# A change to a kernel

A Trainium2 kernel in Tile for eight cores. Each change is traced through the code before it is run; then its result is given, and at the end why.

## The inputs

From the reference program:

~~~python
kernel_name = 'mk_vit_tower_cls_d1_tok_img768_r4_b87bd7'
~~~

The reference program's inputs, by name, type and shape, before any split over the cores:

~~~text
x: bfloat16 [16, 3, 96, 96]
cls_tok: bfloat16 [1, 1, 192]
L0_tok_W: bfloat16 [3840, 192]
L0_tok_b: bfloat16 [192]
L0_tok_gamma: bfloat16 [192]
L0_tok_beta: bfloat16 [192]
L0_attn_w_qkv: bfloat16 [192, 576]
L0_attn_b_qkv: bfloat16 [576]
L0_attn_w_l: bfloat16 [12, 12]
L0_attn_b_l: bfloat16 [12]
L0_attn_w_w: bfloat16 [12, 12]
L0_attn_b_w: bfloat16 [12]
L0_attn_w_proj: bfloat16 [192, 192]
L0_attn_b_proj: bfloat16 [192]
L0_ffn_router_w: bfloat16 [8, 192]
L0_ffn_w1: bfloat16 [8, 512, 192]
L0_ffn_w2: bfloat16 [8, 192, 512]
~~~

## The kernel

This version passes the check below.

~~~python
from concourse import mybir
from concourse import bass
BF = mybir.dt.bfloat16
F32 = mybir.dt.float32
ALU = mybir.AluOpType
ACT = mybir.ActivationFunctionType
AX = mybir.AxisListType
ENG = mybir.EngineType
SHARD = ("core_a", "core_b", "hbm")
N = 37
T = 74
R = 101
D = 192
SHIFTS = [(0, 0), (-1, -1), (-1, 1), (1, -1), (1, 1)]
GROUPS = [list(range(8))]
def input_shard_spec():
    return {
        "x": (SHARD, None, None, None),
        "L0_ffn_w1": (SHARD, None, None),
        "L0_ffn_w2": (SHARD, None, None),
    }
def kernel(tc, ins, outs):
    nc = tc.nc
    out = outs[0]
    with tc.sbuf_pool(name="sb", bufs=1) as sb, tc.psum_pool(name="ps", bufs=2) as ps, tc.manual_schedule(
        engines={ENG.PE, ENG.Activation, ENG.DVE, ENG.SP, ENG.Pool}
    ):
        def S(shape, dt=BF, name=None):
            return sb.tile(shape, dt, name=name)
        def P(shape, dt, tag, name, bufs=2):
            return ps.tile(shape, dt, name=name, tag=tag, bufs=bufs)
        xs = S([36, 18, 96], name="xs")
        xsrc = ins["x"].rearrange("b c h w -> (b c h w)").rearrange("(p r w) -> p r w", p=36, r=16)
        xrow = ins["x"].rearrange("b c h w -> (b c h) w")
        nc.vector.memset(xs[0:1, 0, :], 0.0)
        nc.vector.memset(xs[32:36, 17, :], 0.0)
        junk = S([128, 512], name="junk")
        nc.vector.memset(junk[:], 0.0)
        nc.scalar.preload_act_table_set("natural_log_exp_and_others")
        ident = S([128, 128], name="ident")
        nc.gpsimd.memset(ident[:], 0.0)
        nc.gpsimd.affine_select(out=ident[:], in_=ident[:], compare_op=ALU.not_equal, fill=1.0, base=0, pattern=[[-1, 128]], channel_multiplier=1)
        XT = S([128, 30, 128], name="XT")
        nc.vector.memset(XT[:, :, 0:1], 0.0)
        nc.vector.memset(XT[:, :, 37:65], 0.0)
        top = xrow[15:575, :].rearrange("(p r) w -> p r w", r=16)[:, 0, :]
        bot = xrow[16:576, :].rearrange("(p r) w -> p r w", r=16)[:, 0, :]
        Wt = S([128, 15, 2, D], name="Wt")
        Wv = ins["L0_tok_W"].rearrange("(n p t) d -> p n t d", p=128, t=2)
        vec = S([1, 4, D], name="vec")
        hw = S([12, 25], name="hw")
        w1n = S([128, 4, D], name="w1n")
        w2n = S([96, 2, 512], name="w2n")
        wq = S([97, 2, 576], name="wq")
        wp = S([97, 2, D], name="wp")
        rwn = S([8, D], name="rwn")
        blt = S([97, 12], name="blt")
        def ld(o, i):
            nc.sync.dma_start(out=o, in_=i)
        def ldW(i):
            ld(Wt[:, 3 * i : 3 * i + 3], Wv[:, 3 * i : 3 * i + 3])
        def row(k):
            return ins[k].rearrange("(o d) -> o d", o=1)
        ld(xs[:, 1:17, :], xsrc)
        ld(xs[1:36, 0, :], top)
        ld(xs[0:35, 17, :], bot)
        ldW(0)
        ldW(1)
        ld(vec[:, 0, :], row("L0_tok_b"))
        ld(vec[:, 1, :], row("L0_tok_gamma"))
        ldW(3)
        ld(vec[:, 2, :], row("L0_tok_beta"))
        ldW(2)
        ld(vec[:, 3, :], ins["cls_tok"].rearrange("a b d -> (a b) d"))
        ld(hw[:, 0:12], ins["L0_attn_w_l"][:, :])
        ldW(4)
        ld(hw[:, 12:24], ins["L0_attn_w_w"].rearrange("g h -> h g"))
        ld(w1n[:], ins["L0_ffn_w1"].rearrange("e (p c) h -> p (e c) h", c=4))
        ld(hw[:, 24:25], ins["L0_attn_b_w"].rearrange("(h o) -> h o", o=1))
        ld(wq[0:96], ins["L0_attn_w_qkv"].rearrange("(j p) c -> p j c", j=2))
        ld(w2n[:], ins["L0_ffn_w2"].rearrange("e (j p) i -> p (e j) i", j=2))
        ld(wp[0:96], ins["L0_attn_w_proj"].rearrange("(j p) c -> p j c", j=2))
        xv = S([36, 3, 6, 18, 16], name="xv")
        nc.gpsimd.memset(xv[:, 0, 5, :, 15:16], 0.0)
        nc.gpsimd.memset(xv[:, 2, 0, :, 0:1], 0.0)
        w1a = S([96, 8, 2, 512], name="w1a")
        w2a = S([128, 8, 4, D], name="w2a")
        cc1 = tc.collective(replica_groups=GROUPS, shared_outs=[w1a[:], w2a[:]], sems=2)
        cc = cc1.__enter__()
        E = S([12, D], name="E")
        nc.gpsimd.memset(E[:], 1.0)
        nc.gpsimd.affine_select(out=E[:], in_=E[:], compare_op=ALU.is_ge, fill=0.0, base=0, pattern=[[1, D]], channel_multiplier=-16)
        nc.gpsimd.affine_select(out=E[:], in_=E[:], compare_op=ALU.is_ge, fill=0.0, base=15, pattern=[[-1, D]], channel_multiplier=16)
        nc.gpsimd.dma_start(out=rwn[:], in_=ins["L0_ffn_router_w"][:, :])
        nc.gpsimd.dma_start(out=blt[96:97, :], in_=ins["L0_attn_b_l"].rearrange("(o g) -> o g", o=1))
        nc.gpsimd.dma_start(out=wq[96:97, 1, :], in_=ins["L0_attn_b_qkv"].rearrange("(o g) -> o g", o=1))
        nc.gpsimd.dma_start(out=wp[96:97, 1, :], in_=ins["L0_attn_b_proj"].rearrange("(o g) -> o g", o=1))
        oh = S([2, R], name="oh")
        nc.gpsimd.memset(oh[:], 1.0)
        nc.gpsimd.affine_select(out=oh[:], in_=oh[:], compare_op=ALU.is_ge, fill=0.0, base=0, pattern=[[1, R]], channel_multiplier=-64)
        nc.gpsimd.affine_select(out=oh[:], in_=oh[:], compare_op=ALU.is_ge, fill=0.0, base=N - 1, pattern=[[-1, R]], channel_multiplier=64)
        vmask = S([R, 128], F32, name="vmask")
        nc.gpsimd.memset(vmask[:], 0.1)
        nc.gpsimd.affine_select(out=vmask[0:64], in_=vmask[0:64], compare_op=ALU.is_ge, fill=0.0, base=N - 1, pattern=[[0, 128]], channel_multiplier=-1)
        acs = S([128, 8, 4, 128], name="acs")
        nc.gpsimd.memset(acs[:, :, :, 37:64], 0.0)
        xT = S([96, 2, 128], name="xT")
        nc.gpsimd.memset(xT[:, :, 37:64], 0.0)
        PT = S([111, 4, 2, 64], name="PT")
        nc.gpsimd.memset(PT[:, :, 0, N:64], 0.0)
        eps = S([128, 1], F32, name="eps")
        nc.vector.memset(eps[:], 1e-5)
        mrow = S([1, R], name="mrow")
        crow = S([1, R], name="crow")
        nc.vector.memset(mrow[:], 1.0)
        nc.vector.memset(crow[:], 0.0)
        nc.vector.memset(mrow[:, 37:64], 0.0)
        for b in range(2):
            nc.vector.memset(mrow[:, b * 64 : b * 64 + 1], 0.0)
            nc.vector.memset(crow[:, b * 64 : b * 64 + 1], 1.0)
        hT = S([97, 2, T], name="hT")
        nc.vector.memset(hT[96:97, :, :], 1.0)
        qT = S([97, 2, T], name="qT")
        nc.vector.memset(qT[96:97], 1.0)
        vsw = S([97, 2, 2], name="vsw")
        nc.vector.memset(vsw[96:97], 1.0)
        msk = S([36, 2], name="msk")
        mi = S([36, 2], F32, name="mi")
        nc.vector.tensor_reduce(out=mi[:, 0:1], in_=ident[0:36, 0:36:6], axis=AX.X, op=ALU.add)
        nc.vector.tensor_reduce(out=mi[:, 1:2], in_=ident[0:36, 5:36:6], axis=AX.X, op=ALU.add)
        nc.vector.tensor_scalar(out=msk[:], in0=mi[:], scalar1=-1.0, scalar2=1.0, op0=ALU.mult, op1=ALU.add)
        pz = P([128, 512], F32, "z", "pz", bufs=1)
        def warm(n):
            for _ in range(n):
                nc.tensor.matmul(pz[:], lhsT=junk[:, 0:128], rhs=junk[:], start=True, stop=True)
        xw = xs[:].rearrange("p r (w j) -> p w r j", j=16)
        nc.vector.tensor_copy(out=xv[:, 1, :, 1:17], in_=xw[:, :, 1:17])
        edge = xs[:, 0:18:17, :]
        nc.vector.tensor_tensor(out=edge, in0=edge, in1=msk[:].unsqueeze(2).to_broadcast([36, 2, 96]), op=ALU.mult)
        nc.vector.tensor_copy(out=xv[:, 0, 0:5], in_=xs[:, :, 1:81].rearrange("p r (w j) -> p w r j", j=16))
        nc.vector.tensor_copy(out=xv[:, 0, 5, :, 0:15], in_=xs[:, :, 81:96])
        nc.vector.tensor_copy(out=xv[:, 2, 1:6], in_=xs[:, :, 15:95].rearrange("p r (w j) -> p w r j", j=16))
        nc.vector.tensor_copy(out=xv[:, 2, 0, :, 1:16], in_=xs[:, :, 0:15])
        identr = ident[0:36, 0:36].rearrange("p (b c h) -> p c b h", b=2, c=3)
        XTv = XT[:].rearrange("p n (b x) -> p n b x", b=2)
        pt = P([R, D], F32, "d", "pt", bufs=1)
        def patch(k, s):
            dy, dx = SHIFTS[s]
            px = P([128, 2, 3, 2, 36], F32, "abcab"[k], "px%d" % s)
            for t in range(2):
                pv_ = px[:, t].rearrange("p c b (h w) -> p c b h w", w=6)
                for pw in range(6):
                    c0 = (1 - dy) * 16 + t
                    src = xv[:, 1 + dx, pw].rearrange("p r j -> p (r j)")
                    nc.tensor.matmul(pv_[:, :, :, :, pw], lhsT=src[:, c0 : c0 + 255 : 2], rhs=identr, start=True, stop=True)
            o = XTv[:, 6 * s : 6 * s + 6, :, 1:37]
            i = px[:].rearrange("p t c b n -> p (t c) b n")
            if s != 2:
                nc.scalar.copy(out=o, in_=i)
            else:
                nc.vector.tensor_copy(out=o, in_=i)
        def tok(s):
            for c in range(3):
                for t in range(2):
                    nc.tensor.matmul(pt[:], lhsT=XT[:, 6 * s + 3 * t + c, 0:R], rhs=Wt[:, 3 * s + c, t], start=(s == 0 and c == 0 and t == 0), stop=False)
        warm(6)
        patch(0, 0)
        warm(1)
        tok(0)
        patch(1, 1)
        patch(2, 3)
        patch(3, 2)
        tok(1)
        patch(4, 4)
        tok(3)
        tok(2)
        tok(4)
        nc.tensor.matmul(pt[:], lhsT=mrow[:], rhs=vec[:, 0], start=False, stop=True)
        G = S([R, D], F32, name="G")
        Bt = S([R, D], F32, name="Bt")
        pg = P([R, 2, D], F32, "c", "pg")
        nc.tensor.matmul(pg[:, 0], lhsT=mrow[:], rhs=vec[:, 1], start=True, stop=True)
        nc.tensor.matmul(pg[:, 1], lhsT=mrow[:], rhs=vec[:, 2], start=True, stop=False)
        nc.tensor.matmul(pg[:, 1], lhsT=crow[:], rhs=vec[:, 3], start=False, stop=True)
        nc.scalar.copy(out=G[:], in_=pg[:, 0])
        nc.scalar.copy(out=Bt[:], in_=pg[:, 1])
        phw = P([96, 2, 32], F32, "a", "phw")
        for j in range(2):
            nc.tensor.matmul(phw[:, j, 0:25], lhsT=E[:, j * 96 : (j + 1) * 96], rhs=hw[:], start=True, stop=True)
        wle = S([96, 2, 12], name="wle")
        wwe = S([96, 2, 13], F32, name="wwe")
        nc.scalar.mul(out=wle[:], in_=phw[:, :, 0:12], mul=0.25)
        nc.scalar.copy(out=wwe[:], in_=phw[:, :, 12:25])
        prw = P([96, 2, 8], BF, "b", "prw")
        for j in range(2):
            nc.tensor.transpose(out=prw[:, j], in_=rwn[:, j * 96 : (j + 1) * 96], identity=ident[0:8, 0:8])
        rwT = S([96, 2, 8], name="rwT")
        nc.scalar.copy(out=rwT[:], in_=prw[:])
        WL = S([96, 2, 12, T], name="WL")
        WW = S([96, 2, 12, T], name="WW")
        nc.vector.tensor_copy(out=WL[:], in_=wle[:].unsqueeze(3).to_broadcast([96, 2, 12, T]))
        nc.gpsimd.tensor_copy(out=WW[:], in_=wwe[:, :, 0:12].unsqueeze(3).to_broadcast([96, 2, 12, T]))
        kp = S([97, 2, 12, T], name="kp")
        nc.gpsimd.tensor_copy(out=kp[96:97, 1], in_=blt[96:97].unsqueeze(2).to_broadcast([1, 12, T]))
        w1m = S([96, 2, 512], name="w1m")
        w2m = S([128, 4, D], name="w2m")
        pw1 = P([96, 2, 512], BF, "a", "pw1")
        for j in range(2):
            for c in range(4):
                nc.tensor.transpose(out=pw1[:, j, c * 128 : (c + 1) * 128], in_=w1n[:, c, j * 96 : (j + 1) * 96], identity=ident[:])
        pw2 = P([128, 4, D], BF, "b", "pw2")
        for c in range(4):
            for j in range(2):
                nc.tensor.transpose(out=pw2[:, c, j * 96 : (j + 1) * 96], in_=w2n[:, j, c::4], identity=ident[0:96, 0:96])
        def w1evac(k):
            nc.scalar.copy(out=w1m[:, k // 2, (k % 2) * 256 : (k % 2) * 256 + 256], in_=pw1[:, k // 2, (k % 2) * 256 : (k % 2) * 256 + 256])
        def w2evac(k):
            nc.scalar.copy(out=w2m[:, k], in_=pw2[:, k])
        def stats(src, nm):
            st6 = S([R, 6], F32, name=nm + "6")
            mv = S([R, 2], F32, name=nm + "mv")
            ln = S([R, 1], F32, name=nm + "ln")
            rs = S([R, 1], F32, name=nm + "rs")
            nc.vector.bn_stats(out=st6[:], in_=src)
            nc.vector.bn_aggr(out=mv[:], in_=st6[:])
            nc.scalar.activation(out=ln[:], in_=mv[:, 1:2], func=ACT.Ln, bias=eps[0:R])
            nc.scalar.activation(out=rs[:], in_=ln[:], func=ACT.Exp, scale=-0.5)
            return mv, rs
        mv, rs = stats(pt[:], "lt")
        w1evac(0)
        w1evac(1)
        h = S([R, D], F32, name="h")
        tg = S([R, D], F32, name="tg")
        nc.vector.scalar_tensor_tensor(out=tg[:], in0=pt[:], scalar=mv[:, 0:1], in1=G[:], op0=ALU.subtract, op1=ALU.mult)
        nc.vector.scalar_tensor_tensor(out=h[:], in0=tg[:], scalar=rs[:], in1=Bt[:], op0=ALU.mult, op1=ALU.add)
        def norm_T(src, nm):
            mv, rs = stats(src, nm)
            z = S([R, D], name=nm + "z")
            nc.vector.tensor_scalar(out=z[:], in0=src, scalar1=mv[:, 0:1], scalar2=None, op0=ALU.subtract)
            dg = S([R, 128], name=nm + "dg")
            nc.vector.tensor_scalar(out=dg[:], in0=ident[0:R, :], scalar1=rs[:], scalar2=None, op0=ALU.mult)
            pT = P([96, 2, 2, N], F32, "d", nm + "pT", bufs=1)
            for j in range(2):
                nc.tensor.matmul(pT[:, j], lhsT=z[:, j * 96 : (j + 1) * 96], rhs=dg[:].rearrange("p (b x) -> p b x", b=2)[:, :, 0:N], start=True, stop=True)
            return pT[:].rearrange("p j b n -> p j (b n)")
        pT = norm_T(h[:], "la")
        w1evac(2)
        w1evac(3)
        for k in range(4):
            w2evac(k)
        r1, r2 = cc.sems
        i1 = cc.remote_dma_broadcast_einops(w1a[:].rearrange("p e j i -> p e (j i)"), w1m[:].rearrange("p j i -> p (j i)"), remote_sem=r1, repeat="R p f -> S p R f")
        i2 = cc.remote_dma_broadcast_einops(w2a[:].rearrange("p e c h -> p e (c h)"), w2m[:].rearrange("p c h -> p (c h)"), remote_sem=r2, repeat="R p f -> S p R f")
        warm(4)
        nc.vector.tensor_copy(out=hT[0:96], in_=pT)
        def proj(psum, c0):
            for j in range(2):
                cs = slice(c0 + j * 96, c0 + j * 96 + 96)
                nc.tensor.matmul(psum[:, j], lhsT=wq[0:96, 0, cs], rhs=hT[0:96, 0], start=True, stop=False)
                nc.tensor.matmul(psum[:, j], lhsT=wq[0:97, 1, cs], rhs=hT[0:97, 1], start=False, stop=True)
        pk = P([96, 2, T], F32, "a", "pk")
        proj(pk, 192)
        pq = P([96, 2, T], F32, "b", "pq")
        proj(pq, 0)
        pv = P([96, 2, T], F32, "c", "pv")
        proj(pv, 384)
        kT = S([96, 2, T], name="kT")
        nc.vector.tensor_copy(out=kT[:], in_=pk[:])
        nc.scalar.copy(out=qT[0:96], in_=pq[:])
        vT = S([96, 2, T], name="vT")
        nc.scalar.copy(out=vT[:], in_=pv[:])
        H6 = [slice(0, 6), slice(6, 12)]
        pS = []
        for g in range(2):
            for j in range(2):
                nc.vector.tensor_tensor(out=kp[0:96, j, H6[g]], in0=kT[:, j].unsqueeze(1).to_broadcast([96, 6, T]), in1=WL[:, j, H6[g]], op=ALU.mult)
            pS_ = P([128, 6, N], F32, "c", "pS%d" % g)
            for b in range(2):
                q0, q1 = (0, 64) if b == 0 else (N, T)
                o = pS_[64 * b : 64 * b + (q1 - q0)]
                nc.tensor.matmul(o, lhsT=qT[0:96, 0, q0:q1], rhs=kp[0:96, 0, H6[g], b * N : b * N + N], start=True, stop=False)
                nc.tensor.matmul(o, lhsT=qT[0:97, 1, q0:q1], rhs=kp[0:97, 1, H6[g], b * N : b * N + N], start=False, stop=True)
            pS.append(pS_)
        vp = S([96, 2, 2, 12, N], name="vp")
        def vscale(eng, j, g0, g1):
            n = g1 - g0
            eng.tensor_tensor(out=vp[:, j, :, g0:g1].rearrange("p b g m -> p g b m"), in0=vT[:, j].rearrange("p (b m) -> p b m", b=2).unsqueeze(1).to_broadcast([96, n, 2, N]), in1=WW[:, j, g0:g1].rearrange("p g (b m) -> p g b m", b=2), op=ALU.mult)
        vscale(nc.gpsimd, 1, 0, 12)
        for g in range(6):
            nc.scalar.mul(out=vp[:, 0, :, g], in_=vT[:, 0].rearrange("p (b m) -> p b m", b=2), mul=wwe[:, 0, g : g + 1])
        mx = S([R, 12], F32, name="mx")
        Sm = S([R, 12, N], F32, name="Sm")
        Pe = S([R, 12, N], name="Pe")
        zs = S([R, 12], F32, name="zs")
        zr = S([R, 12], F32, name="zr")
        Pn = S([R, 12, N], name="Pn")
        for g in range(2):
            nc.vector.tensor_reduce(out=mx[:, H6[g]], in_=pS[g][0:R], axis=AX.X, op=ALU.max)
        for g in range(2):
            nc.vector.tensor_tensor(out=Sm[:, H6[g]], in0=pS[g][0:R], in1=mx[:, H6[g]].unsqueeze(2).to_broadcast([R, 6, N]), op=ALU.subtract)
            nc.scalar.activation(out=Pe[:, H6[g]], in_=Sm[:, H6[g]], func=ACT.Exp)
        vscale(nc.vector, 0, 6, 12)
        vs = S([96, 2, 2], F32, name="vs")
        nc.vector.tensor_reduce(out=vs[:], in_=vT[:].rearrange("p j (b m) -> p j b m", b=2), axis=AX.X, op=ALU.add)
        nc.vector.tensor_tensor(out=vsw[0:96], in0=vs[:], in1=wwe[:, :, 12:13].to_broadcast([96, 2, 2]), op=ALU.mult)
        V2 = S([111, 2, 4, D], name="V2")
        for c2 in range(2):
            for b in range(2):
                pV = P([111, 2, D], F32, "ab"[c2], "pV%d%d" % (b, c2))
                for cc2 in range(2):
                    ch = c2 * 2 + cc2
                    for j in range(2):
                        nc.tensor.matmul(pV[:, cc2], lhsT=vp[:, j, b, ch * 3 : ch * 3 + 3].rearrange("p g m -> p (g m)"), rhs=wp[0:96, j], start=(j == 0), stop=(j == 1))
                nc.scalar.copy(out=V2[:, b, c2 * 2 : c2 * 2 + 2], in_=pV[:])
        pr = P([2, D], F32, "b", "pr")
        nc.tensor.matmul(pr[:], lhsT=vsw[0:96, 0], rhs=wp[0:96, 0], start=True, stop=False)
        nc.tensor.matmul(pr[:], lhsT=vsw[0:97, 1], rhs=wp[0:97, 1], start=False, stop=True)
        rv = S([2, D], name="rv")
        nc.scalar.copy(out=rv[:], in_=pr[:])
        for g in range(2):
            nc.vector.tensor_reduce(out=zs[:, H6[g]], in_=Pe[:, H6[g]], axis=AX.X, op=ALU.add)
        nc.vector.reciprocal(out=zr[:], in_=zs[:])
        for g in range(2):
            nc.vector.tensor_tensor(out=Pn[:, H6[g]], in0=Pe[:, H6[g]], in1=zr[:, H6[g]].unsqueeze(2).to_broadcast([R, 6, N]), op=ALU.mult)
        pPT = P([111, 4, 128], BF, "c", "pPT")
        for ch in range(4):
            nc.tensor.transpose(out=pPT[:, ch, 0:R], in_=Pn[:, ch * 3 : ch * 3 + 3].rearrange("p g m -> p (g m)"), identity=ident[0:R, 0:R])
        po = P([R, D], F32, "d", "po", bufs=1)
        nc.tensor.matmul(po[:], lhsT=oh[:], rhs=rv[:], start=True, stop=False)
        nc.vector.tensor_copy(out=PT[:, :, :, 0:N], in_=pPT[:].rearrange("p c (b x) -> p c b x", b=2)[:, :, :, 0:N])
        for b in range(2):
            for ch in range(4):
                m = 64 if b == 0 else N
                nc.tensor.matmul(po[64 * b : 64 * b + m], lhsT=PT[:, ch, b, 0:m], rhs=V2[:, b, ch], start=False, stop=(ch == 3))
        h2 = S([R, D], F32, name="h2")
        nc.vector.tensor_tensor(out=h2[:], in0=po[:], in1=h[:], op=ALU.add)
        pX = norm_T(h2[:], "lf")
        nc.scalar.preload_act_table_set("silu_and_others")
        xTv = xT[:].rearrange("p j (b x) -> p j b x", b=2)[:, :, :, 0:N]
        nc.vector.tensor_copy(out=xTv, in_=pX.rearrange("p j (b n) -> p j b n", b=2))
        cc.wait_inc(r1, i1, acquire=[w1a[:]])
        cc.wait_inc(r2, i2, acquire=[w2a[:]])
        cc1.__exit__(None, None, None)
        ima = S([128, 8, 8], F32, name="ima")
        cc2 = tc.collective(replica_groups=GROUPS, shared_outs=[ima[:]], sems=1)
        cci = cc2.__enter__()
        pl = P([R, 8], F32, "d", "pl", bufs=1)
        def up(e):
            pu = P([128, 4, T], F32, "ab"[e % 2], "pu%d" % e)
            for c in range(4):
                for j in range(2):
                    nc.tensor.matmul(pu[:, c], lhsT=w1a[:, e, j, c * 128 : (c + 1) * 128], rhs=xTv[:, j], start=(j == 0), stop=(j == 1))
            return pu
        def act(e, pu):
            nc.scalar.activation(out=acs[:, e].rearrange("p c (b x) -> p c b x", b=2)[:, :, :, 0:N], in_=pu[:].rearrange("p c (b n) -> p c b n", b=2), func=ACT.Silu)
        pds = {}
        def down(e):
            if e % 2 == 0:
                pds[e // 2] = P([R, 2, D], F32, "ccab"[e // 2], "pd%d" % e)
            pd = pds[e // 2]
            for c in range(4):
                nc.tensor.matmul(pd[:, e % 2], lhsT=acs[:, e, c, 0:R], rhs=w2a[:, e, c], start=(c == 0), stop=(c == 3))
        for j in range(2):
            nc.tensor.matmul(pl[:], lhsT=xT[:, j, 0:R], rhs=rwT[:, j], start=(j == 0), stop=(j == 1))
        pu0 = up(0)
        pu1 = up(1)
        pu2 = up(2)
        t8 = S([R, 8], F32, name="t8")
        nc.vector.max(out=t8[:], in_=pl[:])
        lg = S([R, 8], F32, name="lg")
        nc.vector.tensor_copy(out=lg[:], in_=pl[:])
        sh = S([R, 8], F32, name="sh")
        nc.vector.tensor_scalar(out=sh[:], in0=lg[:], scalar1=t8[:, 0:1], scalar2=None, op0=ALU.subtract)
        th = S([R, 8], F32, name="th")
        nc.scalar.activation(out=th[:], in_=sh[:], func=ACT.Tanh, scale=0.5)
        act(0, pu0)
        act(1, pu1)
        nc.vector.memset(t8[:, 2:8], 3.0e38)
        rep = S([R, 8], F32, name="rep")
        nc.vector.match_replace(out=rep[:], in_to_replace=t8[:], in_values=lg[:], imm_value=-3.0e38)
        sel = S([R, 8], F32, name="sel")
        dn = S([R, 8], F32, name="dn")
        nc.vector.tensor_scalar(out=dn[:], in0=th[:], scalar1=-1.0, scalar2=1.0, op0=ALU.mult, op1=ALU.add)
        nc.vector.tensor_tensor(out=sel[:], in0=rep[:], in1=lg[:], op=ALU.not_equal)
        nc.vector.reciprocal(out=dn[:], in_=dn[:])
        ex = S([R, 8], F32, name="ex")
        nc.vector.scalar_tensor_tensor(out=ex[:], in0=th[:], scalar=1.0, in1=dn[:], op0=ALU.add, op1=ALU.mult)
        zx = S([R, 1], F32, name="zx")
        nc.vector.tensor_reduce(out=zx[:], in_=ex[:], axis=AX.X, op=ALU.add)
        se = S([R, 8], F32, name="se")
        nc.vector.tensor_tensor(out=se[:], in0=sel[:], in1=ex[:], op=ALU.mult)
        zi = S([R, 1], F32, name="zi")
        nc.vector.reciprocal(out=zi[:], in_=zx[:])
        zib = S([R, 128], F32, name="zib")
        nc.vector.tensor_scalar(out=zib[:], in0=vmask[:], scalar1=zi[:], scalar2=None, op0=ALU.mult)
        act(2, pu2)
        pi = P([128, 8], F32, "d", "pi", bufs=1)
        nc.tensor.matmul(pi[:], lhsT=zib[:], rhs=ex[:], start=True, stop=True)
        im = S([128, 8], F32, name="im")
        nc.vector.tensor_scalar(out=im[:], in0=pi[:], scalar1=0.91 / 8, scalar2=None, op0=ALU.add)
        (ri,) = cci.sems
        ii = cci.remote_dma_broadcast_einops(ima[:], im[:], remote_sem=ri, repeat="R p f -> S p R f")
        cci.wait_inc(ri, ii, acquire=[ima[:]])
        cc2.__exit__(None, None, None)
        fa = S([R, 8, D], name="fa")
        cc3 = tc.collective(replica_groups=GROUPS, shared_outs=[fa[:]], sems=1)
        ccf = cc3.__enter__()
        act(3, up(3))
        down(0)
        act(4, up(4))
        down(1)
        act(5, up(5))
        down(2)
        act(6, up(6))
        down(3)
        act(7, up(7))
        down(4)
        down(5)
        down(6)
        down(7)
        bal = S([R, 8], F32, name="bal")
        nc.vector.tensor_reduce(out=bal[:], in_=ima[0:R].rearrange("p r e -> p e r"), axis=AX.X, op=ALU.add)
        nc.vector.reciprocal(out=bal[:], in_=bal[:])
        cw = S([R, 8], F32, name="cw")
        cz = S([R, 1], F32, name="cz")
        nc.vector.tensor_tensor(out=cw[:], in0=se[:], in1=bal[:], op=ALU.mult)
        nc.vector.tensor_reduce(out=cz[:], in_=cw[:], axis=AX.X, op=ALU.add)
        nc.vector.reciprocal(out=cz[:], in_=cz[:])
        nc.vector.tensor_scalar(out=cw[:], in0=cw[:], scalar1=cz[:], scalar2=None, op0=ALU.mult)
        y = h2
        fin = S([R, D], name="fin")
        for e in range(8):
            y2 = fin if e == 7 else S([R, D], F32, name="y%d" % e)
            nc.vector.scalar_tensor_tensor(out=y2[:], in0=pds[e // 2][:, e % 2], scalar=cw[:, e : e + 1], in1=y[:], op0=ALU.mult, op1=ALU.add)
            y = y2
        (rf,) = ccf.sems
        fi = ccf.remote_dma_broadcast_einops(fa[:], fin[:], remote_sem=rf, repeat="R p f -> S p R f")
        ccf.wait_inc(rf, fi, acquire=[fa[:]])
        cc3.__exit__(None, None, None)
        ov = out.rearrange("(r b) t d -> b t r d", r=8)
        nc.sync.dma_start(out=ov[0], in_=fa[0:N])
        nc.scalar.dma_start(out=ov[1], in_=fa[64 : 64 + N])
~~~

## The check

Each version is built for the chip and then run in the instruction-level simulator with its race detector on. The run must end, and the outputs must be finite and agree with the reference within bounds. A version can fail by a data race, a semaphore race, a deadlock, NaN or inf, wrong values, a read of memory that it has not written, or a refusal by the build. The simulator fills memory that was never written with NaN and refuses most reads of bytes that still belong to an earlier tile. Tile gives a tile its slot at its first write; tiles of one tag take their slots in the order in which the code first writes them, while other ready work may be reordered; a deadlock over slots is found when the kernel is built. The race detector takes semaphore waits and drains, with what follows from them, as order. Queue order serves between TensorE's matmuls and transposes, except in the row-tile case below; on another engine it does not order a compute instruction's write after an earlier compute instruction's read, whatever the distance. It also counts as data races, when nothing orders them, two engines on one PSUM bank and 32-partition quadrant, reads included; two matmuls from different row tiles of one tiling mode into one bank and quadrant; and two Pool instructions in which different Q7 cores both read or both write the same 16 partitions, the cores being counted from each operand's start partition. A wait on an engine's compute instruction covers its earlier compute instructions. Most reads of SBUF or PSUM bytes last written under another tensor's name are refused, padding included.

## Change 1, to the kernel above

~~~diff
--- before.py
+++ after.py
@@ -37,14 +37,14 @@
         junk = S([128, 512], name="junk")
         nc.vector.memset(junk[:], 0.0)
         nc.scalar.preload_act_table_set("natural_log_exp_and_others")
+        top = xrow[15:575, :].rearrange("(p r) w -> p r w", r=16)[:, 0, :]
+        bot = xrow[16:576, :].rearrange("(p r) w -> p r w", r=16)[:, 0, :]
+        nc.gpsimd.dma_start(out=xs[1:36, 0, :], in_=top)
+        nc.gpsimd.dma_start(out=xs[0:35, 17, :], in_=bot)
         ident = S([128, 128], name="ident")
         nc.gpsimd.memset(ident[:], 0.0)
         nc.gpsimd.affine_select(out=ident[:], in_=ident[:], compare_op=ALU.not_equal, fill=1.0, base=0, pattern=[[-1, 128]], channel_multiplier=1)
         XT = S([128, 30, 128], name="XT")
-        nc.vector.memset(XT[:, :, 0:1], 0.0)
-        nc.vector.memset(XT[:, :, 37:65], 0.0)
-        top = xrow[15:575, :].rearrange("(p r) w -> p r w", r=16)[:, 0, :]
-        bot = xrow[16:576, :].rearrange("(p r) w -> p r w", r=16)[:, 0, :]
         Wt = S([128, 15, 2, D], name="Wt")
         Wv = ins["L0_tok_W"].rearrange("(n p t) d -> p n t d", p=128, t=2)
         vec = S([1, 4, D], name="vec")
@@ -62,27 +62,27 @@
         def row(k):
             return ins[k].rearrange("(o d) -> o d", o=1)
         ld(xs[:, 1:17, :], xsrc)
-        ld(xs[1:36, 0, :], top)
-        ld(xs[0:35, 17, :], bot)
         ldW(0)
         ldW(1)
         ld(vec[:, 0, :], row("L0_tok_b"))
         ld(vec[:, 1, :], row("L0_tok_gamma"))
         ldW(3)
+        ld(hw[:, 0:12], ins["L0_attn_w_l"][:, :])
+        ld(hw[:, 12:24], ins["L0_attn_w_w"].rearrange("g h -> h g"))
+        ldW(2)
+        ld(hw[:, 24:25], ins["L0_attn_b_w"].rearrange("(h o) -> h o", o=1))
         ld(vec[:, 2, :], row("L0_tok_beta"))
-        ldW(2)
+        ldW(4)
         ld(vec[:, 3, :], ins["cls_tok"].rearrange("a b d -> (a b) d"))
-        ld(hw[:, 0:12], ins["L0_attn_w_l"][:, :])
-        ldW(4)
-        ld(hw[:, 12:24], ins["L0_attn_w_w"].rearrange("g h -> h g"))
         ld(w1n[:], ins["L0_ffn_w1"].rearrange("e (p c) h -> p (e c) h", c=4))
-        ld(hw[:, 24:25], ins["L0_attn_b_w"].rearrange("(h o) -> h o", o=1))
         ld(wq[0:96], ins["L0_attn_w_qkv"].rearrange("(j p) c -> p j c", j=2))
         ld(w2n[:], ins["L0_ffn_w2"].rearrange("e (j p) i -> p (e j) i", j=2))
         ld(wp[0:96], ins["L0_attn_w_proj"].rearrange("(j p) c -> p j c", j=2))
         xv = S([36, 3, 6, 18, 16], name="xv")
         nc.gpsimd.memset(xv[:, 0, 5, :, 15:16], 0.0)
         nc.gpsimd.memset(xv[:, 2, 0, :, 0:1], 0.0)
+        nc.gpsimd.memset(XT[:, :, 0:1], 0.0)
+        nc.gpsimd.memset(XT[:, :, 37:65], 0.0)
         w1a = S([96, 8, 2, 512], name="w1a")
         w2a = S([128, 8, 4, D], name="w2a")
         cc1 = tc.collective(replica_groups=GROUPS, shared_outs=[w1a[:], w2a[:]], sems=2)
@@ -110,27 +110,19 @@
         nc.gpsimd.memset(PT[:, :, 0, N:64], 0.0)
         eps = S([128, 1], F32, name="eps")
         nc.vector.memset(eps[:], 1e-5)
-        mrow = S([1, R], name="mrow")
-        crow = S([1, R], name="crow")
-        nc.vector.memset(mrow[:], 1.0)
-        nc.vector.memset(crow[:], 0.0)
-        nc.vector.memset(mrow[:, 37:64], 0.0)
-        for b in range(2):
-            nc.vector.memset(mrow[:, b * 64 : b * 64 + 1], 0.0)
-            nc.vector.memset(crow[:, b * 64 : b * 64 + 1], 1.0)
-        hT = S([97, 2, T], name="hT")
-        nc.vector.memset(hT[96:97, :, :], 1.0)
-        qT = S([97, 2, T], name="qT")
-        nc.vector.memset(qT[96:97], 1.0)
-        vsw = S([97, 2, 2], name="vsw")
-        nc.vector.memset(vsw[96:97], 1.0)
         msk = S([36, 2], name="msk")
         mi = S([36, 2], F32, name="mi")
         nc.vector.tensor_reduce(out=mi[:, 0:1], in_=ident[0:36, 0:36:6], axis=AX.X, op=ALU.add)
         nc.vector.tensor_reduce(out=mi[:, 1:2], in_=ident[0:36, 5:36:6], axis=AX.X, op=ALU.add)
         nc.vector.tensor_scalar(out=msk[:], in0=mi[:], scalar1=-1.0, scalar2=1.0, op0=ALU.mult, op1=ALU.add)
-        pz = P([128, 512], F32, "z", "pz", bufs=1)
+        mrow = S([1, R], name="mrow")
+        crow = S([1, R], name="crow")
+        hT = S([97, 2, T], name="hT")
+        qT = S([97, 2, T], name="qT")
+        vsw = S([97, 2, 2], name="vsw")
+        kp = S([97, 2, 12, T], name="kp")
         def warm(n):
+            pz = P([128, 512], F32, "z", "pz", bufs=1)
             for _ in range(n):
                 nc.tensor.matmul(pz[:], lhsT=junk[:, 0:128], rhs=junk[:], start=True, stop=True)
         xw = xs[:].rearrange("p r (w j) -> p w r j", j=16)
@@ -162,20 +154,41 @@
         def tok(s):
             for c in range(3):
                 for t in range(2):
-                    nc.tensor.matmul(pt[:], lhsT=XT[:, 6 * s + 3 * t + c, 0:R], rhs=Wt[:, 3 * s + c, t], start=(s == 0 and c == 0 and t == 0), stop=False)
+                    nc.tensor.matmul(pt[:], lhsT=XT[:, 6 * s + 3 * t + c, 0:R], rhs=Wt[:, 3 * s + c, t], start=(s == 0 and c == 0 and t == 0), stop=(s == 4 and c == 2 and t == 1))
         warm(6)
         patch(0, 0)
         warm(1)
+        patch(1, 1)
         tok(0)
-        patch(1, 1)
         patch(2, 3)
         patch(3, 2)
+        patch(4, 4)
+        nc.vector.memset(mrow[:], 1.0)
+        nc.vector.memset(crow[:], 0.0)
+        nc.vector.memset(mrow[:, 37:64], 0.0)
+        for b in range(2):
+            nc.vector.memset(mrow[:, b * 64 : b * 64 + 1], 0.0)
+            nc.vector.memset(crow[:, b * 64 : b * 64 + 1], 1.0)
+        nc.vector.memset(hT[96:97, :, :], 1.0)
+        nc.vector.memset(qT[96:97], 1.0)
+        nc.vector.memset(vsw[96:97], 1.0)
         tok(1)
-        patch(4, 4)
         tok(3)
+        phw = P([96, 2, 32], F32, "c", "phw")
+        for j in range(2):
+            nc.tensor.matmul(phw[:, j, 0:25], lhsT=E[:, j * 96 : (j + 1) * 96], rhs=hw[:], start=True, stop=True)
+        wle = S([96, 2, 12], name="wle")
+        wwe = S([96, 2, 13], F32, name="wwe")
+        nc.scalar.mul(out=wle[:], in_=phw[:, :, 0:12], mul=0.25)
+        nc.scalar.copy(out=wwe[:], in_=phw[:, :, 12:25])
+        WL = S([96, 2, 12, T], name="WL")
+        WW = S([96, 2, 12, T], name="WW")
+        nc.vector.tensor_copy(out=WL[:], in_=wle[:].unsqueeze(3).to_broadcast([96, 2, 12, T]))
+        nc.gpsimd.tensor_copy(out=WW[:], in_=wwe[:, :, 0:12].unsqueeze(3).to_broadcast([96, 2, 12, T]))
+        nc.gpsimd.tensor_copy(out=kp[96:97, 1], in_=blt[96:97].unsqueeze(2).to_broadcast([1, 12, T]))
         tok(2)
+        nc.tensor.matmul(pt[:], lhsT=mrow[:], rhs=vec[:, 0], start=False, stop=False)
         tok(4)
-        nc.tensor.matmul(pt[:], lhsT=mrow[:], rhs=vec[:, 0], start=False, stop=True)
         G = S([R, D], F32, name="G")
         Bt = S([R, D], F32, name="Bt")
         pg = P([R, 2, D], F32, "c", "pg")
@@ -184,24 +197,11 @@
         nc.tensor.matmul(pg[:, 1], lhsT=crow[:], rhs=vec[:, 3], start=False, stop=True)
         nc.scalar.copy(out=G[:], in_=pg[:, 0])
         nc.scalar.copy(out=Bt[:], in_=pg[:, 1])
-        phw = P([96, 2, 32], F32, "a", "phw")
-        for j in range(2):
-            nc.tensor.matmul(phw[:, j, 0:25], lhsT=E[:, j * 96 : (j + 1) * 96], rhs=hw[:], start=True, stop=True)
-        wle = S([96, 2, 12], name="wle")
-        wwe = S([96, 2, 13], F32, name="wwe")
-        nc.scalar.mul(out=wle[:], in_=phw[:, :, 0:12], mul=0.25)
-        nc.scalar.copy(out=wwe[:], in_=phw[:, :, 12:25])
         prw = P([96, 2, 8], BF, "b", "prw")
         for j in range(2):
             nc.tensor.transpose(out=prw[:, j], in_=rwn[:, j * 96 : (j + 1) * 96], identity=ident[0:8, 0:8])
         rwT = S([96, 2, 8], name="rwT")
         nc.scalar.copy(out=rwT[:], in_=prw[:])
-        WL = S([96, 2, 12, T], name="WL")
-        WW = S([96, 2, 12, T], name="WW")
-        nc.vector.tensor_copy(out=WL[:], in_=wle[:].unsqueeze(3).to_broadcast([96, 2, 12, T]))
-        nc.gpsimd.tensor_copy(out=WW[:], in_=wwe[:, :, 0:12].unsqueeze(3).to_broadcast([96, 2, 12, T]))
-        kp = S([97, 2, 12, T], name="kp")
-        nc.gpsimd.tensor_copy(out=kp[96:97, 1], in_=blt[96:97].unsqueeze(2).to_broadcast([1, 12, T]))
         w1m = S([96, 2, 512], name="w1m")
         w2m = S([128, 4, D], name="w2m")
         pw1 = P([96, 2, 512], BF, "a", "pw1")
@@ -212,6 +212,7 @@
         for c in range(4):
             for j in range(2):
                 nc.tensor.transpose(out=pw2[:, c, j * 96 : (j + 1) * 96], in_=w2n[:, j, c::4], identity=ident[0:96, 0:96])
+        warm(4)
         def w1evac(k):
             nc.scalar.copy(out=w1m[:, k // 2, (k % 2) * 256 : (k % 2) * 256 + 256], in_=pw1[:, k // 2, (k % 2) * 256 : (k % 2) * 256 + 256])
         def w2evac(k):
@@ -227,8 +228,8 @@
             nc.scalar.activation(out=rs[:], in_=ln[:], func=ACT.Exp, scale=-0.5)
             return mv, rs
         mv, rs = stats(pt[:], "lt")
-        w1evac(0)
-        w1evac(1)
+        for k in range(4):
+            w1evac(k)
         h = S([R, D], F32, name="h")
         tg = S([R, D], F32, name="tg")
         nc.vector.scalar_tensor_tensor(out=tg[:], in0=pt[:], scalar=mv[:, 0:1], in1=G[:], op0=ALU.subtract, op1=ALU.mult)
@@ -244,14 +245,11 @@
                 nc.tensor.matmul(pT[:, j], lhsT=z[:, j * 96 : (j + 1) * 96], rhs=dg[:].rearrange("p (b x) -> p b x", b=2)[:, :, 0:N], start=True, stop=True)
             return pT[:].rearrange("p j b n -> p j (b n)")
         pT = norm_T(h[:], "la")
-        w1evac(2)
-        w1evac(3)
         for k in range(4):
             w2evac(k)
         r1, r2 = cc.sems
         i1 = cc.remote_dma_broadcast_einops(w1a[:].rearrange("p e j i -> p e (j i)"), w1m[:].rearrange("p j i -> p (j i)"), remote_sem=r1, repeat="R p f -> S p R f")
         i2 = cc.remote_dma_broadcast_einops(w2a[:].rearrange("p e c h -> p e (c h)"), w2m[:].rearrange("p c h -> p (c h)"), remote_sem=r2, repeat="R p f -> S p R f")
-        warm(4)
         nc.vector.tensor_copy(out=hT[0:96], in_=pT)
         def proj(psum, c0):
             for j in range(2):
@@ -269,18 +267,19 @@
         nc.scalar.copy(out=qT[0:96], in_=pq[:])
         vT = S([96, 2, T], name="vT")
         nc.scalar.copy(out=vT[:], in_=pv[:])
-        H6 = [slice(0, 6), slice(6, 12)]
+        HS = [slice(0, 7), slice(7, 12)]
         pS = []
         for g in range(2):
             for j in range(2):
-                nc.vector.tensor_tensor(out=kp[0:96, j, H6[g]], in0=kT[:, j].unsqueeze(1).to_broadcast([96, 6, T]), in1=WL[:, j, H6[g]], op=ALU.mult)
-            pS_ = P([128, 6, N], F32, "c", "pS%d" % g)
+                nc.vector.tensor_tensor(out=kp[0:96, j, HS[g]], in0=kT[:, j].unsqueeze(1).to_broadcast([96, (7, 5)[g], T]), in1=WL[:, j, HS[g]], op=ALU.mult)
+            pS_ = P([128, (7, 5)[g], N], F32, "c", "pS%d" % g)
             for b in range(2):
                 q0, q1 = (0, 64) if b == 0 else (N, T)
                 o = pS_[64 * b : 64 * b + (q1 - q0)]
-                nc.tensor.matmul(o, lhsT=qT[0:96, 0, q0:q1], rhs=kp[0:96, 0, H6[g], b * N : b * N + N], start=True, stop=False)
-                nc.tensor.matmul(o, lhsT=qT[0:97, 1, q0:q1], rhs=kp[0:97, 1, H6[g], b * N : b * N + N], start=False, stop=True)
+                nc.tensor.matmul(o, lhsT=qT[0:96, 0, q0:q1], rhs=kp[0:96, 0, HS[g], b * N : b * N + N], start=True, stop=False)
+                nc.tensor.matmul(o, lhsT=qT[0:97, 1, q0:q1], rhs=kp[0:97, 1, HS[g], b * N : b * N + N], start=False, stop=True)
             pS.append(pS_)
+        warm(3)
         vp = S([96, 2, 2, 12, N], name="vp")
         def vscale(eng, j, g0, g1):
             n = g1 - g0
@@ -291,14 +290,11 @@
         mx = S([R, 12], F32, name="mx")
         Sm = S([R, 12, N], F32, name="Sm")
         Pe = S([R, 12, N], name="Pe")
-        zs = S([R, 12], F32, name="zs")
-        zr = S([R, 12], F32, name="zr")
-        Pn = S([R, 12, N], name="Pn")
         for g in range(2):
-            nc.vector.tensor_reduce(out=mx[:, H6[g]], in_=pS[g][0:R], axis=AX.X, op=ALU.max)
+            nc.vector.tensor_reduce(out=mx[:, HS[g]], in_=pS[g][0:R], axis=AX.X, op=ALU.max)
         for g in range(2):
-            nc.vector.tensor_tensor(out=Sm[:, H6[g]], in0=pS[g][0:R], in1=mx[:, H6[g]].unsqueeze(2).to_broadcast([R, 6, N]), op=ALU.subtract)
-            nc.scalar.activation(out=Pe[:, H6[g]], in_=Sm[:, H6[g]], func=ACT.Exp)
+            nc.vector.tensor_tensor(out=Sm[:, HS[g]], in0=pS[g][0:R], in1=mx[:, HS[g]].unsqueeze(2).to_broadcast([R, (7, 5)[g], N]), op=ALU.subtract)
+            nc.scalar.activation(out=Pe[:, HS[g]], in_=Sm[:, HS[g]], func=ACT.Exp)
         vscale(nc.vector, 0, 6, 12)
         vs = S([96, 2, 2], F32, name="vs")
         nc.vector.tensor_reduce(out=vs[:], in_=vT[:].rearrange("p j (b m) -> p j b m", b=2), axis=AX.X, op=ALU.add)
@@ -312,26 +308,35 @@
                     for j in range(2):
                         nc.tensor.matmul(pV[:, cc2], lhsT=vp[:, j, b, ch * 3 : ch * 3 + 3].rearrange("p g m -> p (g m)"), rhs=wp[0:96, j], start=(j == 0), stop=(j == 1))
                 nc.scalar.copy(out=V2[:, b, c2 * 2 : c2 * 2 + 2], in_=pV[:])
-        pr = P([2, D], F32, "b", "pr")
+        pr = P([2, D], F32, "z", "pr", bufs=1)
         nc.tensor.matmul(pr[:], lhsT=vsw[0:96, 0], rhs=wp[0:96, 0], start=True, stop=False)
         nc.tensor.matmul(pr[:], lhsT=vsw[0:97, 1], rhs=wp[0:97, 1], start=False, stop=True)
         rv = S([2, D], name="rv")
         nc.scalar.copy(out=rv[:], in_=pr[:])
+        zs = S([R, 12], F32, name="zs")
+        zr = S([R, 12], F32, name="zr")
+        Pn = S([R, 12, N], name="Pn")
+        nc.vector.tensor_reduce(out=zs[:, HS[0]], in_=Pe[:, HS[0]], axis=AX.X, op=ALU.add)
+        nc.vector.tensor_reduce(out=zs[:, HS[1]], in_=Pe[:, HS[1]], axis=AX.X, op=ALU.add)
+        nc.vector.reciprocal(out=zr[:, HS[0]], in_=zs[:, HS[0]])
+        nc.gpsimd.tensor_tensor(out=Pn[:, HS[1]], in0=Pe[:, HS[1]], in1=zs[:, HS[1]].unsqueeze(2).to_broadcast([R, 5, N]), op=ALU.divide)
+        nc.vector.tensor_tensor(out=Pn[:, HS[0]], in0=Pe[:, HS[0]], in1=zr[:, HS[0]].unsqueeze(2).to_broadcast([R, 7, N]), op=ALU.mult)
+        pPT = []
         for g in range(2):
-            nc.vector.tensor_reduce(out=zs[:, H6[g]], in_=Pe[:, H6[g]], axis=AX.X, op=ALU.add)
-        nc.vector.reciprocal(out=zr[:], in_=zs[:])
-        for g in range(2):
-            nc.vector.tensor_tensor(out=Pn[:, H6[g]], in0=Pe[:, H6[g]], in1=zr[:, H6[g]].unsqueeze(2).to_broadcast([R, 6, N]), op=ALU.mult)
-        pPT = P([111, 4, 128], BF, "c", "pPT")
-        for ch in range(4):
-            nc.tensor.transpose(out=pPT[:, ch, 0:R], in_=Pn[:, ch * 3 : ch * 3 + 3].rearrange("p g m -> p (g m)"), identity=ident[0:R, 0:R])
+            pPT_ = P([111, 2, 128], BF, "c", "pPT%d" % g)
+            for c in range(2):
+                ch = 2 * g + c
+                nc.tensor.transpose(out=pPT_[:, c, 0:R], in_=Pn[:, ch * 3 : ch * 3 + 3].rearrange("p g m -> p (g m)"), identity=ident[0:R, 0:R])
+            pPT.append(pPT_)
         po = P([R, D], F32, "d", "po", bufs=1)
         nc.tensor.matmul(po[:], lhsT=oh[:], rhs=rv[:], start=True, stop=False)
-        nc.vector.tensor_copy(out=PT[:, :, :, 0:N], in_=pPT[:].rearrange("p c (b x) -> p c b x", b=2)[:, :, :, 0:N])
-        for b in range(2):
-            for ch in range(4):
+        for g in range(2):
+            nc.vector.tensor_copy(out=PT[:, 2 * g : 2 * g + 2, :, 0:N], in_=pPT[g][:].rearrange("p c (b x) -> p c b x", b=2)[:, :, :, 0:N])
+        for ch in range(4):
+            for b in range(2):
                 m = 64 if b == 0 else N
                 nc.tensor.matmul(po[64 * b : 64 * b + m], lhsT=PT[:, ch, b, 0:m], rhs=V2[:, b, ch], start=False, stop=(ch == 3))
+        warm(5)
         h2 = S([R, D], F32, name="h2")
         nc.vector.tensor_tensor(out=h2[:], in0=po[:], in1=h[:], op=ALU.add)
         pX = norm_T(h2[:], "lf")
@@ -355,16 +360,20 @@
             nc.scalar.activation(out=acs[:, e].rearrange("p c (b x) -> p c b x", b=2)[:, :, :, 0:N], in_=pu[:].rearrange("p c (b n) -> p c b n", b=2), func=ACT.Silu)
         pds = {}
         def down(e):
-            if e % 2 == 0:
-                pds[e // 2] = P([R, 2, D], F32, "ccab"[e // 2], "pd%d" % e)
-            pd = pds[e // 2]
+            if e >= 6:
+                pds[e] = P([R, 1, D], F32, "ab"[e - 6], "pd%d" % e)[:, 0]
+            elif e % 2 == 0:
+                pr_ = P([R, 2, D], F32, "ccz"[e // 2], "pd%d" % e, bufs=2 if e < 4 else 1)
+                pds[e] = pr_[:, 0]
+                pds[e + 1] = pr_[:, 1]
             for c in range(4):
-                nc.tensor.matmul(pd[:, e % 2], lhsT=acs[:, e, c, 0:R], rhs=w2a[:, e, c], start=(c == 0), stop=(c == 3))
+                nc.tensor.matmul(pds[e], lhsT=acs[:, e, c, 0:R], rhs=w2a[:, e, c], start=(c == 0), stop=(c == 3))
         for j in range(2):
             nc.tensor.matmul(pl[:], lhsT=xT[:, j, 0:R], rhs=rwT[:, j], start=(j == 0), stop=(j == 1))
         pu0 = up(0)
         pu1 = up(1)
         pu2 = up(2)
+        pu3 = up(3)
         t8 = S([R, 8], F32, name="t8")
         nc.vector.max(out=t8[:], in_=pl[:])
         lg = S([R, 8], F32, name="lg")
@@ -382,8 +391,8 @@
         dn = S([R, 8], F32, name="dn")
         nc.vector.tensor_scalar(out=dn[:], in0=th[:], scalar1=-1.0, scalar2=1.0, op0=ALU.mult, op1=ALU.add)
         nc.vector.tensor_tensor(out=sel[:], in0=rep[:], in1=lg[:], op=ALU.not_equal)
+        ex = S([R, 8], F32, name="ex")
         nc.vector.reciprocal(out=dn[:], in_=dn[:])
-        ex = S([R, 8], F32, name="ex")
         nc.vector.scalar_tensor_tensor(out=ex[:], in0=th[:], scalar=1.0, in1=dn[:], op0=ALU.add, op1=ALU.mult)
         zx = S([R, 1], F32, name="zx")
         nc.vector.tensor_reduce(out=zx[:], in_=ex[:], axis=AX.X, op=ALU.add)
@@ -394,6 +403,11 @@
         zib = S([R, 128], F32, name="zib")
         nc.vector.tensor_scalar(out=zib[:], in0=vmask[:], scalar1=zi[:], scalar2=None, op0=ALU.mult)
         act(2, pu2)
+        act(3, pu3)
+        act(4, up(4))
+        down(0)
+        act(5, up(5))
+        down(1)
         pi = P([128, 8], F32, "d", "pi", bufs=1)
         nc.tensor.matmul(pi[:], lhsT=zib[:], rhs=ex[:], start=True, stop=True)
         im = S([128, 8], F32, name="im")
@@ -405,34 +419,35 @@
         fa = S([R, 8, D], name="fa")
         cc3 = tc.collective(replica_groups=GROUPS, shared_outs=[fa[:]], sems=1)
         ccf = cc3.__enter__()
-        act(3, up(3))
-        down(0)
-        act(4, up(4))
-        down(1)
-        act(5, up(5))
+        act(6, up(6))
         down(2)
-        act(6, up(6))
+        act(7, up(7))
         down(3)
-        act(7, up(7))
         down(4)
         down(5)
         down(6)
         down(7)
         bal = S([R, 8], F32, name="bal")
         nc.vector.tensor_reduce(out=bal[:], in_=ima[0:R].rearrange("p r e -> p e r"), axis=AX.X, op=ALU.add)
-        nc.vector.reciprocal(out=bal[:], in_=bal[:])
         cw = S([R, 8], F32, name="cw")
         cz = S([R, 1], F32, name="cz")
+        nc.vector.reciprocal(out=bal[:], in_=bal[:])
         nc.vector.tensor_tensor(out=cw[:], in0=se[:], in1=bal[:], op=ALU.mult)
         nc.vector.tensor_reduce(out=cz[:], in_=cw[:], axis=AX.X, op=ALU.add)
         nc.vector.reciprocal(out=cz[:], in_=cz[:])
         nc.vector.tensor_scalar(out=cw[:], in0=cw[:], scalar1=cz[:], scalar2=None, op0=ALU.mult)
+        pacc = P([R, D], F32, "d", "pacc", bufs=1)
+        tmp = S([R, 4, D], name="tmp")
+        for e in range(2, 6):
+            nc.scalar.mul(out=tmp[:, e - 2], in_=pds[e], mul=cw[:, e : e + 1])
+            nc.tensor.matmul(pacc[:], lhsT=ident[0:R, 0:R], rhs=tmp[:, e - 2], start=(e == 2), stop=(e == 5))
         y = h2
+        for e in (0, 1, 6, 7):
+            y2 = S([R, D], F32, name="y%d" % e)
+            nc.vector.scalar_tensor_tensor(out=y2[:], in0=pds[e], scalar=cw[:, e : e + 1], in1=y[:], op0=ALU.mult, op1=ALU.add)
+            y = y2
         fin = S([R, D], name="fin")
-        for e in range(8):
-            y2 = fin if e == 7 else S([R, D], F32, name="y%d" % e)
-            nc.vector.scalar_tensor_tensor(out=y2[:], in0=pds[e // 2][:, e % 2], scalar=cw[:, e : e + 1], in1=y[:], op0=ALU.mult, op1=ALU.add)
-            y = y2
+        nc.vector.tensor_tensor(out=fin[:], in0=pacc[:], in1=y[:], op=ALU.add)
         (rf,) = ccf.sems
         fi = ccf.remote_dma_broadcast_einops(fa[:], fin[:], remote_sem=rf, repeat="R p f -> S p R f")
         ccf.wait_inc(rf, fi, acquire=[fa[:]])
~~~

### Trace

1. Hunks in order.
- `top`/`bot` rows of `xs` go to the Pool DMA queue; the two `XT` memsets go from DVE to Pool.
- SP loads are reordered (`hw`, `vec`).
- Memsets of `mrow`, `crow`, `hT`, `qT`, `vsw` come after `patch(4, 4)`; `kp` is declared earlier; `pz` becomes one tile per `warm` call, tag z, bufs 1.
- `tok` carries the stop flag; the bias matmul precedes `tok(4)`; `phw` moves to tag c and comes earlier, with `WL`, `WW` and the `kp` bias row.
- `warm` calls move or are added; `w1evac` is grouped.
- Heads split 7/5 (`HS`); `pr` moves to tag z; one normalisation half goes to Pool with divide; `pPT` becomes two tiles; the `po` loops swap.
- `down` uses tags c, c, z, a, b; `up(3)` to `up(5)` come earlier; experts 2 to 5 combine through `tmp` and `pacc` (tag d).

2. Edge rows. The DVE memsets `xs[0:1, 0, :]` and `xs[32:36, 17, :]` precede the Pool DMAs in code. `xs[0:35, 17, :]` overlaps the memset on partitions 32 to 34. Could the memset land last? The overlap is a write after a write on one tile, which Tile tracks and guards with a semaphore. Partition 35 of row 17 and partition 0 of row 0 keep their zeros; rows 1 to 16 come from `xsrc`. All 18 rows are written before `xv` reads them. The Pool queue waits only on early DVE memsets, and DVE's wait for `ident` comes after them, so no cycle forms.

3. `XT` on Pool. Columns 0 and 37:65 are zeroed on 128 partitions from 0; the patch copies write 1:37 and 65:101. `tok` reads 0:101, all written. Both memsets start at partition 0 and touch disjoint columns, so no different-core conflict arises.

4. Late memsets. `mrow` and `crow` are read by the bias and `pg` matmuls, both later in code. `hT[96:97]`, `qT[96:97]` and `vsw[96:97]` are read in `proj`, the scores and `pr`, later still. DVE reaches the memsets after the s=2 patch copy, whose PE source is already ahead of them. Closed by code order.

5. `pt` group. Start is in `tok(0)` at c=0, t=0. Then come `tok(1)`, `tok(3)`, `tok(2)`, the bias with `start=False, stop=False`, and `tok(4)`, whose last trip (s=4, c=2, t=1) sets stop. It is one start and one stop in one bank, and `stats(pt[:], "lt")` follows the stop.

6. PSUM total: a, b, c at two banks make 6, plus d and z make 8. Largest tiles: `px` 432 × 4 = 1728 bytes, `pS0` 7 × 37 × 4 = 1036, `pd4` 1536. Each fits 2048.

7. Tag c by first write: px (s=3) slot 0, phw 1, pg 0, pv 1, pS0 0, pS1 1, pPT0 0, pPT1 1, pd0 0, pd2 1. `pg` waits for the scalar copy of px; `pv` for `wle`/`wwe`; `pPT0` for the `Sm` subtract on `pS0`. Each release depends on work ahead of the waiter.

8. Tags a and b. a: px0, px (s=2), pw1, pk, pV00, pV10, pu0, pu2, pu4, pu6, pd6. b: px1, px4, prw, pw2, pq, pV01, pV11, pu1, pu3, pu5, pu7, pd7. Does `up(3)` stall before any activation? It takes the slot of pV11, copied out on ScalarE long before. `up(4)` needs `act(0)`, which follows `th`; `th` needs DVE work on `pl`, and the `pl` matmul precedes every `up` on PE. Last trips: pd6 needs `act(4)`, pd7 needs `act(5)`, both issued. No cycle.

9. Tags z and d. z: pz for warm(6), 1, 4, 3, then pr, pz for 5, then pd4. The pz after pr waits for the `rv` copy, and the `po` matmul before it needs `rv` anyway. d: pt, pT, po, pT, pl, pi, pacc. `pi` waits for DVE's reads of `pl`; `pacc` waits for `im`. PE reaches `pi` after `down(1)`, whose inputs do not need `pi`. These orders are acyclic. The repeated name `pz` belongs to tiles under one explicit tag, the way loop tiles share slots; nothing printed forbids it.

10. Score split. g=0 covers heads 0:7 (rhs 7 × 37 = 259 columns), g=1 7:12 (185); both are under 512. Partitions 0:64 and 64:101 are written, and 0:101 is read. Reductions, broadcasts `[R, (7, 5)[g], N]` and `Pe` slices agree in shape, and no use of `H6` remains.

11. Pool divide. `Pn[:, 7:12]` = `Pe` / `zs`, all in SBUF, all from partition 0 on 101 partitions. `zs[:, HS[1]]` is reduced on DVE before it in code; the missing reciprocal for 7:12 has no reader. The Trainium skill says ordinary elementwise work on GpSimd computes in fp32, but does not list divide for or against. The softmax sum is at least about 1, so no zero divisor arises. This stays a small build risk.

12. Transposes. pPT0 takes heads 0:6, pPT1 6:12, so the second waits for both writers of `Pn`. Each writes 101 bf16 columns; the Trainium skill says an odd count pairs the last slot with zero. That zeroes column 101, which no one reads, and the start of c=1 at byte 256 is aligned. `PT[:, 2*g : 2*g+2]` gets 0:37 and 64:101.

13. `po`. The `oh` matmul starts all 101 partitions. Then for ch 0 to 3, b=0 adds on 0:64 and b=1 on 64:101: disjoint quadrants, no further start, so interleaving loses nothing. Stops fall at ch=3.

14. Early phw. `E` is written on Pool and `hw` columns 0:25 by three loads, all before in code; `wle`, `wwe`, `WL`, `WW` follow. `blt` is loaded before the `kp` row copy. `kp[96, 0]` is never written, but the j=0 matmul reads `kp[0:96, 0]` only.

15. Combine. `pds[0..5]` are halves of three tiles, and `pds[6]`, `pds[7]` single tiles; keys 0 to 7 all exist. A second `start=True` in a shared tile comes after the first half's stop and clears bits, not data. ScalarE reads pd2 (c) and pd4 (z); DVE reads pd0 (c), pd6 (a), pd7 (b): different banks. `nc.scalar.mul` with a `[P, 1]` fp32 operand matches the `wwe` form. `pacc` sums four bf16 terms through `ident` in fp32: start at e=2, stop at e=5. `fin` has one PSUM input. Every expert enters once, and `h2` enters through `y`. The bf16 rounding of four terms is of the order of the output's own.

16. Space: `tmp` adds 1536 bytes per partition while three fp32 `y` tiles of 768 go, so the total falls.

17. Weighing: no certain fault was found. The riskiest new access is the Pool write of `Pn[:, HS[1]]` read by the pPT1 transpose, closed by Tile's dependency on the `Pn` tile. What is left is whether the build takes divide on that engine. The forecast is a pass.

Verdict before the run: it passes the check (chance of passing: 83 in 100).

### Result

The version was refused by the build.

~~~text
AssertionError: tensor_tensor on nc.gpsimd: divide with in0 dt.bfloat16, in1 dt.float32 and out dt.bfloat16 has no Pool-engine datapath: with a floating-point out the Pool engine runs only pow, or add, subtract and mult on floating-point inputs (neuron-cc: NCC_IBIR766 "the Pool engine only supports pow/add/subtract/mult for float TensorTensor", or NCC_IXCG966 / NCC_IXCG083 when in0 is a 32- or 64-bit integer); use nc.vector.tensor_tensor
~~~

## Trying a fix

The build refuses a `tensor_tensor` on `nc.gpsimd` with `ALU.divide`, in0 bfloat16, in1 float32 and out bfloat16. The line is the new `Pn[:, HS[1]]` normalisation: `Pe` is bf16, `zs` is F32 and `Pn` is bf16. For a floating-point output the message leaves Pool only pow, add, subtract and mult. Step 11 left this open as a build risk. The change divided on Pool because its reciprocal covers only `zr[:, HS[0]]`. A repair can supply `zr` for heads 7:12 and a Pool multiply by it. This keeps the 7/5 split across the engines, which the message's own advice, `nc.vector.tensor_tensor`, would give up. The other Pool `tensor_tensor`, in `vscale`, already uses `ALU.mult`.

~~~diff
--- before.py
+++ after.py
@@ -319,6 +319,6 @@
         nc.vector.tensor_reduce(out=zs[:, HS[0]], in_=Pe[:, HS[0]], axis=AX.X, op=ALU.add)
         nc.vector.tensor_reduce(out=zs[:, HS[1]], in_=Pe[:, HS[1]], axis=AX.X, op=ALU.add)
-        nc.vector.reciprocal(out=zr[:, HS[0]], in_=zs[:, HS[0]])
-        nc.gpsimd.tensor_tensor(out=Pn[:, HS[1]], in0=Pe[:, HS[1]], in1=zs[:, HS[1]].unsqueeze(2).to_broadcast([R, 5, N]), op=ALU.divide)
+        nc.vector.reciprocal(out=zr[:], in_=zs[:])
+        nc.gpsimd.tensor_tensor(out=Pn[:, HS[1]], in0=Pe[:, HS[1]], in1=zr[:, HS[1]].unsqueeze(2).to_broadcast([R, 5, N]), op=ALU.mult)
         nc.vector.tensor_tensor(out=Pn[:, HS[0]], in0=Pe[:, HS[0]], in1=zr[:, HS[0]].unsqueeze(2).to_broadcast([R, 7, N]), op=ALU.mult)
         pPT = []
~~~

Multiply on floating-point inputs is among the operations the message allows. Both reductions write all 12 columns of `zs` before the reciprocal, so `zr` is complete when Pool and DVE read it, and Tile orders those reads. No tile, slot or byte is added. The open risk is a second fault that the early refusal hid, in the rearranged PSUM tags or the Pool work around partition 96; the traced orders show no cycle, so a pass is likely. Chance of passing: 86 in 100.

The patched version passed the check.

The run confirms that the patched version builds and passes the check; it was not run on a chip. The patch cures the fault: no divide is left on Pool, and heads 7:12 are still normalised there. It gives up the Pool half's independence of DVE's reciprocal, since the product now waits for `zr`. No other printed line holds the same slip. The run did not test the change's other hunks singly.

## Why change 1 failed

The rule comes from the message: whether Pool can run a `tensor_tensor` depends on the ALU operation together with the dtypes, and no order of events or correct operand shape makes up for a missing datapath. Before the change these heads were protected because both halves were normalised on DVE, as a product with the reciprocal, and no divide was issued on any engine.

On a chip. The build refuses this version, so no program exists and nothing reaches a chip.

The trace in hindsight. Step 11 went wrong. It met the exact line but kept it as "a small build risk", and step 17 forecast a pass around it. The step looked at memory, partitions, write order and a zero divisor, and did not establish that the engine has the operation. The printed code gave a warning: `ALU.divide` appears nowhere in the kernel before the change, where quotients are a DVE `reciprocal` followed by `ALU.mult` (the norms scale by an `Exp` from ScalarE instead), and Pool's only `tensor_tensor`, in `vscale`, is a mult.

Step 6 has a smaller slip: it lists `px`, `pS0` and `pd4` as the largest PSUM tiles, but `pz` (512 × 4) and `pw1` (2 × 512 × 2) each take 2048 bytes; they fill a bank exactly, so its conclusion stands. The run showed no second fault, and the patched version keeps the other lines of the change as they were.

To carry over. When a change moves an elementwise instruction to the Pool engine, check the ALU operation together with its dtypes: with a floating-point output, Pool `tensor_tensor` takes only pow, or add, subtract and mult on floating-point inputs, so a divide can become a DVE reciprocal and a mult.
